# A change to a kernel

A Trainium2 kernel in Tile. Each change is traced through the code before it is run; then its result is given, and at the end why.

## The inputs

From the reference program:

~~~python
kernel_name = 'mk_cond_resid_d2_seqx_r4_6b2098'
_drawn_inputs = setup_inputs
def setup_inputs(seed: int=0):
    np.random.seed(seed)
    _w = jnp.asarray
    def _rec_inputs():
        import jax
        import jax.numpy as jnp
        _rk = jax.random.key(seed)
        x = -0.0003929 + 0.9999 * jax.random.normal(jax.random.fold_in(_rk, 1), (128, 64, 256), jnp.float32)
        _lenS = 64 - jax.random.randint(jax.random.fold_in(_rk, 7), (128,), 0, max(1, 64 // 4) + 1, jnp.int32)
        _lenS2 = 64 - jax.random.randint(jax.random.fold_in(_rk, 8), (128,), 0, max(1, 64 // 4) + 1, jnp.int32)
        itok_B_0_2 = jax.random.randint(jax.random.fold_in(_rk, 11), (128,), 0, 3, jnp.int32)
        condB_zX = jax.random.uniform(jax.random.fold_in(_rk, 12), (128,), jnp.float32, 0.0, 0.983423)
        condB_zY = jax.random.uniform(jax.random.fold_in(_rk, 13), (128,), jnp.float32, 0.0, 0.979075)
        condB_zR = jax.random.uniform(jax.random.fold_in(_rk, 14), (128,), jnp.float32, 0.0, 0.9968)
        return (x, itok_B_0_2, condB_zX, condB_zY, condB_zR)
    x, itok_B_0_2, condB_zX, condB_zY, condB_zR = _rec_inputs()
    def _L0_cond_setup():
        import jax, jax.numpy as jnp
        import numpy as np
        B, S, D, F, E = (8, 512, 256, 1024, 5)
        def _dense(x, wi_, wo_):
            return jax.nn.relu(x @ wi_) @ wo_
        key = jax.random.key(seed)
        ks = jax.random.split(key, 9)
        sc = 0.02
        return {'hidden_states': jax.random.normal(ks[0], (B, S, D), jnp.float32), 'type_label': jax.random.randint(ks[1], (B,), 0, E, jnp.int32), 'wi': jax.random.normal(ks[2], (E, D, F), jnp.float32) * sc, 'wo': jax.random.normal(ks[3], (E, F, D), jnp.float32) * sc, 'swi': jax.random.normal(ks[4], (2, D, F), jnp.float32) * sc, 'swo': jax.random.normal(ks[5], (2, F, D), jnp.float32) * sc, 'g1': jax.random.normal(ks[6], (3 * D, D), jnp.float32) * sc, 'g2': jax.random.normal(ks[7], (D, 3), jnp.float32) * sc}
    _L0_cond_all = _L0_cond_setup()
    _L0_cond_in = {k: v for k, v in _L0_cond_all.items() if k in ('wi', 'wo', 'swi', 'swo', 'g1', 'g2')}
    del _L0_cond_all
    def _L1_cond_setup():
        import jax, jax.numpy as jnp
        import numpy as np
        key = jax.random.key(seed)
        k1, k2, k3, k4 = jax.random.split(key, 4)
        B, H, W = (64, 256, 256)
        return {'y': jax.random.uniform(k1, (B, H, W), dtype=jnp.float32), 'zX': jax.random.uniform(k2, (B, 1), dtype=jnp.float32), 'zY': jax.random.uniform(k3, (B, 1), dtype=jnp.float32), 'zR': jax.random.uniform(k4, (B, 1), dtype=jnp.float32), 'dx': 1, 'dy': 1}
    _L1_cond_all = _L1_cond_setup()
    _L1_cond_in = {k: v for k, v in _L1_cond_all.items() if k in ()}
    del _L1_cond_all
    return {'x': x, 'itok_B_0_2': itok_B_0_2, 'condB_zX': condB_zX, 'condB_zY': condB_zY, 'condB_zR': condB_zR, 'L0_cond_wi': _L0_cond_in['wi'], 'L0_cond_wo': _L0_cond_in['wo'], 'L0_cond_swi': _L0_cond_in['swi'], 'L0_cond_swo': _L0_cond_in['swo'], 'L0_cond_g1': _L0_cond_in['g1'], 'L0_cond_g2': _L0_cond_in['g2']}
def setup_inputs(seed=0):
    import zlib
    import numpy as np
    out = dict(_drawn_inputs(seed))
    spreads = {}
    factors = {'L0_cond_g1': 8.0, 'L0_cond_g2': 8.0}
    for name, (base, spread) in spreads.items():
        noise = np.random.default_rng([zlib.crc32(name.encode()), seed]).standard_normal(out[name].shape)
        drawn = base * np.exp(spread * noise) if base else spread * noise
        out[name] = jnp.asarray(drawn.astype(out[name].dtype))
    for name, factor in factors.items():
        out[name] = (out[name] * factor).astype(out[name].dtype)
    return out
~~~

## The kernel

This version passes the check below. Parts that the changes do not touch are left out, as marked.

~~~python
from contextlib import ExitStack
import concourse.bass as bass
import concourse.tile as tile
from concourse import mybir
from concourse._compat import with_exitstack
from concourse.masks import make_identity
F32 = mybir.dt.float32
F32R = mybir.dt.float32r
I32 = mybir.dt.int32
AF = mybir.ActivationFunctionType
ALU = mybir.AluOpType
AX = mybir.AxisListType
SP = mybir.EngineType.SP
P = 128
B, S, D, F = 128, 64, 256, 1024
NE = 5
NF = F // P
NQ = NF // 2
NB = 4
NU = B // NB + NE * (NB - 1) // NB
NSLOT = NU * NB
NBIG = (B // NB - NE + 2) // 2
NSURE = B // NB + 1 - 2 * NBIG
GROUPS = [(2 * NB * g, 2 * NB) for g in range(NBIG)] + [(u * NB, NB) for u in range(2 * NBIG, NU)]
NG = len(GROUPS)
NRUN = NBIG + NSURE
ST = 4
NT = S // ST
NP = NT // 2
N = ST * B
LAG = 2
NWARM = 8
A11, A12, A22, S1, S2, S3, S4 = range(7)
B11, B21, B22, T1, T2, T3, T4 = range(7)
@with_exitstack
def cond_resid_kernel(ctx: ExitStack, tc: tile.TileContext, xg, xs, xn, itok, z, we, ws, g1, g2, out):
    nc = tc.nc
    const = ctx.enter_context(tc.tile_pool(name="const", bufs=1))
    wpool = ctx.enter_context(tc.tile_pool(name="wpool", bufs=1))
    win = ctx.enter_context(tc.tile_pool(name="win", bufs=2))
    pool4 = ctx.enter_context(tc.tile_pool(name="pool4", bufs=25))
    small = ctx.enter_context(tc.tile_pool(name="small", bufs=16))
    opool = ctx.enter_context(tc.tile_pool(name="opool", bufs=4))
# ... lines 44 to 48 left out
    def psum(name):
        return ppool.tile([P, 512], F32, tag="ps", name=name)
    def seeded(name):
        return pseed.tile([P, 512], F32, tag="pb", name=name)
    def slot4(name, dtype=F32R):
        return pool4.tile([P, 2, 512], dtype, tag="t4", name=name)
    def slot2(name, dtype=F32):
        return small.tile([P, 512], dtype, tag="s2", name=name)
    def mm(out_ap, lhsT, rhs, start, stop):
        tc.keep_in_program_order(
            nc.tensor.matmul(out_ap, lhsT=lhsT, rhs=rhs, start=start, stop=stop, skip_group_check=True)
        )
    class Ordered:
        on = False
# ... lines 63 to 70 left out
    vec, act, gps = (Ordered(engine) for engine in (nc.vector, nc.scalar, nc.gpsimd))
    def in_order(on):
        Ordered.on = on
    def dma(dst, src):
        tc.keep_in_program_order(nc.sync.dma_start(dst, src))
# ... lines 76 to 78 left out
    wsr, wop, wip = {}, {}, {}
    def load_ws(u, c0=0, c1=512):
        if u not in wsr:
            wsr[u] = slot4(f"wsr{u}", F32)
        e, q = divmod(u, NQ)
        dma(wsr[u][:, :, c0:c1], ws[e, :, 2 * q : 2 * q + 2, c0:c1])
    def split_wo(u):
        wop[u] = wpool.tile([P, 2, 2, D], F32R, name=f"wo{u}")
        split(wop[u][:, :, 0, :], wop[u][:, :, 1, :], wsr[u][:, :, 256:512], vec)
    wsum = {}
    def sum_wi(u, eng):
        r = wsr[u]
        s = wsum[u] = slot2(f"wsum{u}")
        s1, s2, s3, s4 = (s[:, i * P : (i + 1) * P] for i in range(4))
        a11, a12, a21, a22 = (r[:, i, j * P : (j + 1) * P] for i in range(2) for j in range(2))
        eng.tensor_tensor(s1, a21, a22, ALU.add)
        eng.tensor_tensor(s2, s1, a11, ALU.subtract)
        eng.tensor_tensor(s3, a11, a21, ALU.subtract)
        eng.tensor_tensor(s4, a12, s2, ALU.subtract)
    def split_wi(u, parts=(0, 1)):
        r = wsr[u]
        if 0 in parts:
            wip[u] = win.tile([P, 2, 7, P], F32R, tag="w", name=f"wi{u}")
        w, a22 = wip[u], r[:, 1, P : 2 * P]
        blocks = ((A11, A22, r[:, 0, 0:256]), (A22, S1, a22)), ((S1, S4 + 1, wsum[u]),)
        for part in parts:
            for b0, b1, src in blocks[part]:
                dst = w[:, :, b0:b1, :].rearrange("p h b c -> p h (b c)")
                split(dst[:, 0, :], dst[:, 1, :], src, vec)
    def keep_wi(u):
        dma(wi_d[u], wip[u].bitcast(F32))
    def load_wi(n, q):
        u = (n % 2) * NQ + q
        w = win.tile([P, 2, 7, P], F32R, tag="w", name=f"wi{n}_{q}")
        dma(w.bitcast(F32), wi_d[u])
        wip[n * NQ + q] = w
    xraw, xop, xsum = {}, {}, {}
    def load_x(p, order=((0, 0), (1, 0), (0, 1), (1, 1))):
        for k, l in order:
            xraw[p, k, l] = slot2(f"xr{p}_{k}{l}")
            dma(xraw[p, k, l], xs[2 * p + l, :, k, :])
    def sum_x(p, i, eng):
        b11, b12, b21, b22 = (xraw[p, k, l] for k in range(2) for l in range(2))
        if i == T1:
            xsum[p, T1] = slot2(f"xt{p}_1")
            eng.tensor_tensor(xsum[p, T1], b12, b11, ALU.subtract)
        elif i == T2:
            xsum[p, T2] = slot2(f"xt{p}_2")
            eng.tensor_tensor(xsum[p, T2], b22, xsum[p, T1], ALU.subtract)
        elif i == T3:
            xsum[p, T3] = slot2(f"xt{p}_3")
            eng.tensor_tensor(xsum[p, T3], b22, b12, ALU.subtract)
        else:
            xsum[p, T4] = slot2(f"xt{p}_4")
            eng.tensor_tensor(xsum[p, T4], b21, xsum[p, T2], ALU.subtract)
    def split_x(p, i, eng):
        src = {B11: (0, 0), B21: (1, 0), B22: (1, 1)}
# ... lines 136 to 158 stand in the diff
    for i in range(2):
        pw = seeded(f"pm_idle{i}")
        for _ in range(NWARM // 2):
            mm(pw, idle[:, :P], idle, True, True)
    it_i = const.tile([P, 1], I32, name="it_i")
    nc.gpsimd.dma_start(it_i, itok)
    zt = const.tile([P, 3], F32, name="zt")
    g1t = opool.tile([P, ST + 2, D], F32, tag="yb", name="g1t")
    g2t = const.tile([P, 2, 3], F32, name="g2t")
    ident = const.tile([P, P], F32, name="ident")
    tab = const.tile([1, NSLOT + NU + 1], I32, name="tab")
    gidx = const.tile([P, NT], I32, name="gidx")
    gone = const.tile([P, 1], I32, name="gone")
    def order_batches():
        make_identity(nc, ident)
        tri = const.tile([P, P], F32, name="tri")
        gps.memset(tri, 1.0)
        gps.affine_select(
            out=tri, in_=tri, compare_op=ALU.is_gt, fill=0.0, base=0, pattern=[[1, P]], channel_multiplier=-1
        )
        ones = const.tile([P, P], F32, name="ones")
        gps.memset(ones, 1.0)
        io_i = const.tile([P, NSLOT], I32, name="io_i")
        gps.iota(io_i, pattern=[[1, NSLOT]], base=0, channel_multiplier=0)
        io = const.tile([P, NSLOT], F32, name="io")
        vec.tensor_copy(io, io_i)
        bc_i = const.tile([P, 1], I32, name="bc_i")
        gps.iota(bc_i, pattern=[[0, 1]], base=0, channel_multiplier=1)
        bc = const.tile([P, 1], F32, name="bc")
        vec.tensor_copy(bc, bc_i)
        it = const.tile([P, 1], F32, name="it")
        vec.tensor_copy(it, it_i)
        vec.tensor_scalar(it, it, 0.0, float(NE - 1), ALU.max, ALU.min)
        oh = const.tile([P, NE], F32, name="oh")
        vec.tensor_scalar(oh, io[:, :NE], it, None, ALU.is_equal)
        yield
        pm = psum("pm_cnt")
        mm(pm[:, 0:NE], tri, oh, True, True)
        mm(pm[:, NE : 2 * NE], ones, oh, True, True)
        rank = const.tile([P, NE], F32, name="rank")
        vec.tensor_copy(rank, pm[:, 0:NE])
        cnt = const.tile([P, NE], I32, name="cnt")
        vec.tensor_scalar(cnt, pm[:, NE : 2 * NE], float(NB - 1), None, ALU.add)
        cntb = const.tile([P, NE], I32, name="cntb")
        vec.tensor_scalar(cntb, cnt, -NB, None, ALU.bitwise_and)
        pad = const.tile([P, NE], F32, name="pad")
        vec.tensor_copy(pad, cntb)
        vec.tensor_scalar(cntb, cntb, -2 * NB, None, ALU.bitwise_and)
        big = const.tile([P, NE], F32, name="big")
        vec.tensor_copy(big, cntb)
        vec.tensor_sub(pad, pad, big)
        base = const.tile([P, 2 * NE + 1], F32, name="base")
        vec.memset(base, 0.0)
        for e in range(2 * NE):
            size = (big if e < NE else pad)[:, e % NE : e % NE + 1]
            vec.tensor_add(base[:, e + 1 : e + 2], base[:, e : e + 1], size)
        inbig = const.tile([P, NE], F32, name="inbig")
        vec.tensor_tensor(inbig, rank, big, ALU.is_lt)
        shift = const.tile([P, NE], F32, name="shift")
        vec.tensor_sub(shift, base[:, NE : 2 * NE], big)
        vec.tensor_add(rank, rank, shift)
        vec.tensor_sub(shift, base[:, 0:NE], shift)
        vec.tensor_mul(shift, shift, inbig)
        vec.tensor_add(rank, rank, shift)
        vec.tensor_mul(rank, rank, oh)
        slot = const.tile([P, 1], F32, name="slot")
        vec.tensor_reduce(slot, rank, AX.X, ALU.add)
        gf = const.tile([P, NT], F32, name="gf")
        slot16 = const.tile([P, 1], F32, name="slot16")
        vec.tensor_scalar(slot16, slot, float(NT), None, ALU.mult)
        vec.tensor_scalar(gf, io[:, :NT], slot16, None, ALU.add)
        vec.tensor_copy(gidx, gf)
# ... lines 231 to 257 stand in the diff
            dma(eo_d[r : r + n, :], zero[:n, :])
    graw, gw, gxr, gx, gval = {}, {}, {}, {}, {}
    def group_tile(g, shape, dtype, name):
        pool, tag = (pool4, "t4") if g < NBIG else (small, "s2")
        return pool.tile(shape, dtype, tag=tag, name=name)
    def load_group_x(g):
        skip = "the table's entries are bounded on the chip"
        s0, n = GROUPS[g]
        xr = group_tile(g, [P, n, 2 * S], F32, f"gxr{g}")
        for j0 in range(0, n, NB):
            _, vals = nc.values_load_multi_w_load_instructions(
                tab[0:1, s0 + j0 : s0 + j0 + NB], engines=(SP,), min_val=0, max_val=B - 1,
                skip_runtime_bounds_check_because=skip,
            )
            for j in range(NB):
                dma(xr[:, j0 + j, :], xg[bass.ds(vals[j], 1), :, :].rearrange("o p k -> p (o k)"))
        gxr[g] = xr
    def group_expert(g):
        s0 = GROUPS[g][0] // NB
        gval[g] = nc.values_load(
            tab[0:1, NSLOT + s0 : NSLOT + s0 + 1], engines=(SP,), min_val=0, max_val=NE - 1,
            skip_runtime_bounds_check_because="the table's entries are bounded on the chip",
        )
    def load_group_w(g):
        group_expert(g)
        for h in range(NQ):
            r = slot4(f"gwr{g}_{h}", F32)
            dma(r, we[bass.ds(gval[g], 1), :, 2 * h : 2 * h + 2, :].rearrange("o p f c -> p (o f) c"))
# ... lines 286 to 289 left out
    def load_first_group():
        load_group_x(0)
        group_expert(0)
        for f in range(NF):
            graw[0, f] = slot2(f"gwr0_{f}")
            dma(graw[0, f], we[bass.ds(gval[0], 1), :, f, :].rearrange("o p c -> p (o c)"))
    def split_group_x(g):
        hi = group_tile(g, [P, 2, GROUPS[g][1], S], F32R, f"gxh{g}")
        lo = group_tile(g, [P, 2, GROUPS[g][1], S], F32R, f"gxl{g}")
        src = gxr.pop(g).rearrange("p j (k s) -> p k j s", k=2)
        act.activation(hi, src, AF.Copy)
        gps.tensor_tensor(lo, src, hi.bitcast(F32), ALU.subtract)
# ... lines 302 to 307 left out
    wgt = const.tile([P, 3], F32, name="wgt")
    cz = const.tile([P, 3], F32, name="cz")
    gate_in = {}
    def gather(dst, src, idx):
        nc.gpsimd.indirect_dma_start(
            out=dst, out_offset=None, in_=src, in_offset=bass.IndirectOffsetOnAxis(ap=idx, axis=0)
        )
    def load_eo(t):
        eot[t] = pool4.tile([P, ST * D], F32, tag="t4", name=f"eo{t}")
        gather(eot[t], eo_d[:, :], gidx[:, t : t + 1])
    def load_y(t):
        yb[t] = opool.tile([P, ST + 2, D], F32, tag="yb", name=f"yb{t}")
        dma(yb[t][:, 2:, :], xn[:, t * ST : (t + 1) * ST, :])
    def load_gate():
        eog = small.tile([P, D], F32, tag="s2", name="eog")
        gather(eog, eo_d.rearrange("r (s d) -> (r s) d", d=D)[:, :], gone)
        gate_in["eo"] = eog
    def gate_shared():
        g = gate_in["s"] = small.tile([P, 4, P], F32, tag="s2", name="gis")
        pt = psum("pt_s")
        for i in range(4):
            tc.keep_in_program_order(
                nc.tensor.transpose(
                    pt[:, i * P : (i + 1) * P], sh[0, i // 2][:, 0, (i % 2) * P : (i % 2 + 1) * P], ident
                )
            )
        vec.tensor_copy(g.rearrange("p i c -> p (i c)"), pt)
    def gate_expert():
        g = gate_in["e"] = small.tile([P, 2, P], F32, tag="s2", name="gie")
        pt = psum("pt_e")
        for i in range(2):
            tc.keep_in_program_order(
# ... lines 340 to 353 stand in the diff
            mm(pl[:, 0:3], gate_in["h"][:, m, :], g2t[:, m, :], m == 0, m == 1)
        nmx = const.tile([P, 1], F32, name="nmx")
        lg = const.tile([P, 3], F32, name="lg")
        vec.tensor_copy(lg, pl[:, 0:3])
        vec.tensor_reduce(nmx, lg, AX.X, ALU.max)
        vec.tensor_scalar(nmx, nmx, -1.0, None, ALU.mult)
        act.activation(lg, lg, AF.Exp, bias=nmx)
        sm = const.tile([P, 1], F32, name="sm")
        vec.tensor_reduce(sm, lg, AX.X, ALU.add)
        vec.reciprocal(sm, sm)
        vec.tensor_scalar(wgt, lg, sm, None, ALU.mult)
    def step_factors():
        vec.tensor_add(cz[:, 0:1], zt[:, 0:1], zt[:, 1:2])
        vec.tensor_scalar(cz[:, 0:1], cz[:, 0:1], -2.0, 1.0, ALU.mult, ALU.add)
        vec.tensor_add(cz[:, 0:1], cz[:, 0:1], zt[:, 2:3])
        vec.tensor_scalar(cz[:, 1:2], zt[:, 2:3], -1.0, None, ALU.mult)
        vec.tensor_scalar(cz[:, 2:3], zt[:, 1:2], 2.0, None, ALU.mult)
    def add_y(t, src, j, rows):
        y = yb[t][:, 2 + rows[0] : 2 + rows[-1] + 1, :]
        vec.scalar_tensor_tensor(y, src, wgt[:, j : j + 1], y, ALU.mult, ALU.add)
    def start_y(t, half):
        e = eot[t].rearrange("p (s d) -> p s d", d=D)
        add_y(t, e[:, 2 * half : 2 * half + 2, :], 0, (2 * half, 2 * half + 1))
    def halo(t):
        if t == 0:
            act.activation(yb[0][:, 1:2, :], yb[0][:, 3:4, :], AF.Copy)
        else:
            act.activation(yb[t][:, 0:2, :], yb[t - 1][:, ST : ST + 2, :], AF.Copy)
    dif = {}
    def half_rows(t, half):
        if t == 0:
            return (2, 2) if half == 0 else (4, 1)
        if t == NT - 1:
            return (1, 2) if half == 0 else (3, 1)
        return (1 + 2 * half, 2)
    def edges(dst, c, eng):
        if eng is act:
            act.activation(dst[..., 0 : D : D - 1], c[..., 1 : D - 1 : D - 3], AF.Copy, scale=2.0)
        else:
            eng.tensor_scalar(dst[..., 0 : D : D - 1], c[..., 1 : D - 1 : D - 3], 2.0, None, ALU.mult)
    def diffuse_a(t, half, eng=gps, edge=gps):
        y = yb[t]
        r0, n = half_rows(t, half)
        c = y[:, r0 : r0 + n, :]
# ... lines 398 to 405 stand in the diff
        if step == 0:
            vec.tensor_mul(q, q, c)
        elif step == 1:
            vec.scalar_tensor_tensor(q, a, zt[:, 0:1], q, ALU.mult, ALU.add)
        else:
            vec.scalar_tensor_tensor(q, b, zt[:, 1:2], q, ALU.mult, ALU.add)
            diffuse_end(t, half)
    def diffuse_end(t, half):
        a, b, q, c = dif.pop((t, half))
        r0, n = half_rows(t, half)
        s0 = ST * t + r0 - 2
        dma(out[:, s0 : s0 + n, :], q)
    ha, hb, accs, late = {}, {}, {}, []
    def product(dst, w, i, x, start, stop):
        for j, (wp, xp) in enumerate(((0, 0), (0, 1), (1, 0))):
            mm(dst, w[:, wp, i, :], x[:, xp, :], start and j == 0, stop and j == 2)
    def hidden(store, key, src):
        h = slot4(f"h{key[0]}_{key[1]}{'ab'[store is hb]}")
        act.activation(h[:, 0, :], src, AF.Relu)
        vec.scalar_tensor_tensor(h[:, 1, :], src, 0.0, h[:, 0, :].bitcast(F32), ALU.max, ALU.subtract)
        store[key] = h
    def run(work):
        for w in work:
            w()
    def finish_late():
        run(late)
        late.clear()
    def unit(n, q, gaps, hooks):
# ... lines 434 to 436 left out
        pa = psum(f"pa{n}_{q}")
        pb = seeded(f"pb{n}_{q}")
        product(pa, w, A11, xop[p, B11], True, False)
        act.activation(pb, pa, AF.Copy)
        finish_late()
        run(gaps[0])
        run(hooks[0])
        product(pb, w, S2, xop[p, T2], False, False)
        product(pa, w, A12, xop[p, B21], False, True)
        u2 = slot2(f"u2_{n}_{q}")
        act.activation(u2, pb, AF.Copy)
        hidden(ha, (n, f), pa)
        run(gaps[1])
        run(hooks[1])
        product(pb, w, S3, xop[p, T3], False, False)
        pd = psum(f"pd{n}_{q}")
        product(pd, w, S1, xop[p, T1], True, False)
        u3 = slot2(f"u3_{n}_{q}")
        act.activation(u3, pb, AF.Copy)
        c22 = slot2(f"c22_{n}_{q}")
        vec.tensor_tensor(c22, pd, u3, ALU.add)
        run(gaps[2])
        run(hooks[2])
        product(pb, w, A22, xop[p, T4], False, True)
        product(pd, w, S4, xop[p, B22], False, True)
        hidden(hb, (n, f + 1), c22)
        hidden(ha, (n, f + 1), pb)
        vec.tensor_tensor(pd, pd, u2, ALU.add)
        late.append(lambda: hidden(hb, (n, f), pd))
        run(hooks[3])
# ... lines 467 to 470 left out
    def plain_tile(n, q, l, w, x, bank, apart=False):
        ps = [bank(f"pu{n}_{q}{l}{f}") for f in range(2)]
        todo = [(k, j, wp, xp) for k in range(2) for j, (wp, xp) in enumerate(((0, 0), (0, 1), (1, 0)))]
        order = [(f, *t) for f in range(2) for t in todo] if apart else [(f, *t) for t in todo for f in range(2)]
        for f, k, j, wp, xp in order:
            mm(ps[f], w[:, wp, f, k * P : (k + 1) * P], x[k][:, xp, :], k + j == 0, k == 1 and j == 2)
        return [lambda f=f: hidden((ha, hb)[l], (n, 2 * q + f), ps[f]) for f in range(2)]
    def plain_units():
        x12 = slot4("x12")
        w = []
        def weights(u):
            w.append(plain_weights(u, wsr[u]))
        def tile(u, l, bank=psum):
            return plain_tile(0, u, l, w[u], (xop[0, B11], xop[0, B21]) if l == 0 else (x12, xop[0, B22]), bank)
        split_x(0, B11, vec)
        weights(0)
# ... lines 487 to 508 stand in the diff
        p, e = divmod(n, 2)
        store = (ha, hb)[l]
        def one(f):
            key = n, l, i
            if key not in accs:
                accs[key] = ppool.tile([P, 2, D], F32, tag="ps", name=f"acc{n}_{l}{i}")
            h, wo = store[n, f], wop[e * NQ + f // 2][:, f % 2, :, :]
            cols = slice(i * P, (i + 1) * P)
            if wide and n == 2 * NP - 1:
                for j in range(2):
                    mm(accs[key][:, 0, :], h[:, 0, cols], wo[:, j, :], f == 0 and j == 0, False)
            elif wide:
                mm(accs[key], h[:, 0, cols], wo, f == 0, False)
            else:
                mm(accs[key][:, 0, :], h[:, 1, cols], wo[:, 0, :], False, f == NF - 1)
# ... lines 524 to 533 left out
    def evacuate(n, l, i):
# ... lines 535 to 537 left out
        if p == 0:
            if (t, e) not in sh:
                sh[t, e] = pool4.tile([P, ST, D], F32, tag="t4", name=f"sh{t}_{e}")
# ... lines 541 to 543 left out
        else:
            for half in (0,) if n == 2 * NP - 1 else (1, 0):
                add_y(t, acc[:, half, :], 1 + e, (i, i))
    def shared_item(n, before, bg):
        last, first = n == 2 * NP - 1, n == 0
        for q in range(NQ):
# ... lines 550 to 558 left out
            if first and q == 0:
                plain_units()
            elif last and q == NQ - 1:
                end_unit(n, gaps, hooks)
            elif not first or q > 1:
# ... lines 564 to 567 left out
        run(row_work(n, 1, 0, range(NF - 2), True))
        finish_late()
        run(wide)
        run(narrow)
        run(bg.get((NQ, 0), []))
        rest = row_work(n, 1, 0, (NF - 2, NF - 1), True)
        w1, _ = tile_b(n, (1,))
        run(rest + w1 + tile_b(n, (0, 1))[1])
        run(bg.get((NQ, 1), []))
        return tile_b(n, (2, 3))
    last_raw, last_op = {}, {}
    def load_last(n):
        q, p = NQ - 1, n // 2
        last_raw["w"] = slot4("w_last", F32)
        dma(last_raw["w"][:, :, 0:256], ws[n % 2, :, 2 * q : 2 * q + 2, 0:256])
        last_raw["x"] = slot2("x_last")
        dma(last_raw["x"], xs[2 * p + 1, :, 0, :])
    def split_last_w(n):
        last_op["w"] = plain_weights("_last", last_raw["w"])
    def split_last_x(n):
        x = last_op["x"] = slot4("x12_last")
        split(x[:, 0, :], x[:, 1, :], last_raw["x"], vec)
    def diagonals():
        d = slot2("diag")
        last_op["d"] = [d[:, i * P : (i + 1) * P] for i in range(3)]
        for dst, f in zip(last_op["d"], (zt[:, 0:1], zt[:, 1:2], cz[:, 0:1])):
            act.activation(dst, ident, AF.Copy, scale=f)
# ... lines 595 to 601 stand in the diff
            run(g)
        for h in hooks:
            run(h)
# ... lines 605 to 618 stand in the diff
            if i == 0:
                for step in range(3):
                    diffuse_b(t - 1, 1, step)
        diffuse_a(t, 0, vec, act)
        for step in range(3):
            diffuse_b(t, 0, step)
        for i in range(2, ST):
            if i == ST - 1:
                diffuse_a(t, 1, vec, act)
                for step in range(3):
                    diffuse_b(t, 1, step)
            run(row_work(n, 1, i, range(NF), True))
            run(row_work(n, 1, i, range(NF), False))
        r = ST
        dx, dy, dc = last_op["d"]
        lin = psum("lin")[:, 0:D]
        mm(lin, dc, y[:, r, :], True, False)
        mm(lin[:, 1:D], dx, y[:, r, 0 : D - 1], False, False)
        mm(lin[:, 0 : D - 1], dx, y[:, r, 1:D], False, False)
        mm(lin[:, 0 : D : D - 1], dx, y[:, r, 1 : D - 1 : D - 3], False, False)
        mm(lin, dy, y[:, r - 1, :], False, False)
# ... lines 640 to 648 stand in the diff
        nc.scalar.dma_start(out[:, S - 1, :], q)
        vec.scalar_tensor_tensor(sq, y[:, r, :], cz[:, 1:2], y[:, r, :], ALU.mult, ALU.mult)
        vec.tensor_tensor(sq, lin, sq, ALU.add)
        nc.sync.dma_start(out[:, S - 2, :], sq)
    hbuf, gacc, total = {}, {}, []
    def up(g, f):
        w, (xh, xl), cols = gw[g, f], gx[g], GROUPS[g][1] * S
        ps = (seeded if f % 2 and cols == 512 else psum)(f"up{g}_{f}")
        todo = [(k, wp, xx) for k in range(2) for wp, xx in ((0, xh), (0, xl), (1, xh))]
        for i, (k, wp, xx) in enumerate(todo):
            mm(ps[:, :cols], w[:, wp, k * P : (k + 1) * P], xx[:, k, :], i == 0, i == len(todo) - 1)
        hi = slot2(f"gh{g}_{f}", F32R)
        lo = slot2(f"gl{g}_{f}", F32R) if cols == 512 else hi[:, 256:512]
# ... lines 662 to 666 left out
    def down(g, fs):
# ... lines 668 to 670 left out
        if fs[0] == 0:
            gacc[g] = [ppool.tile([P, 2, D], F32, tag="ps", name=f"gacc{g}_{i}") for i in range(m)]
        for i in range(m):
            for j, f in enumerate(fs):
                mm(gacc[g][i], h[j][0][:, i * P : (i + 1) * P], w[j][:, :, 256:512], f == 0, False)
        for i in range(m):
            for j, f in enumerate(fs):
                mm(gacc[g][i][:, 0, :], h[j][1][:, i * P : (i + 1) * P], w[j][:, 0, 256:512], False, f == NF - 1)
# ... lines 679 to 682 left out
    def store_group(g, i):
        acc = gacc[g][i]
        o = small.tile([P, D], F32, tag="s2", name=f"ge{g}_{i}")
        if g < NRUN - 1:
# ... lines 687 to 689 left out
            both = small.tile([P, 2, D], F32, tag="s2", name=f"gb{g}_{i}")
# ... lines 691 to 698 left out
    def ahead(g, f):
        if g >= NRUN:
            return
        if f == 0:
# ... lines 703 to 708 left out
            if g + 1 < NRUN:
# ... lines 710 to 712 left out
            if g == NRUN - 2:
                load_x(1)
            if g == NRUN - 1:
                load_wi(2, 0)
                load_wi(2, 1)
        if f == 6 and NBIG <= g + 1 < NRUN - 1:
# ... lines 719 to 721 left out
        if g + 1 < NRUN:
# ... lines 723 to 725 left out
        elif f < 7:
            if f < 4:
                sum_x(1, T1 + f, gps)
            split_x(1, (B11, B21, T2, T3, T1, T4, B22)[f], vec)
    def stream(g0, g1):
        steps = [(g, tuple(range(f, f + LAG))) for g in range(g0, g1) for f in range(0, NF, LAG)]
        for i in range(len(steps) + 1):
            if i < len(steps):
                for f in steps[i][1]:
                    ahead(steps[i][0], f)
                    up(steps[i][0], f)
            if i >= 1:
                down(*steps[i - 1])
    def join(*parts):
        bg = {}
        for part in parts:
            for k, v in part.items():
                bg.setdefault(k, []).extend(v)
        return bg
    def at(k, *work):
        return {divmod(k, 4): list(work)}
    FIRST = 4
# ... lines 748 to 759 stand in the diff
    ordering = order_batches()
# ... lines 761 to 785 stand in the diff
    )
    wide, narrow = shared_item(1, left, bg)
# ... lines 788 to 800 stand in the diff
            for q in range(NQ)
            if n * NQ + q + 2 < 2 * NP * NQ - 1
        }
    def next_x(p):
        if p == NP:
            return {}
        s = {i: [lambda i=i: sum_x(p, i, gps)] for i in (T1, T2, T3, T4)}
        x = {i: [lambda i=i: split_x(p, i, gps if i in (B11, B21, B22) else vec)] for i in range(7)}
        return {
            (1, 0): [lambda: load_x(p)],
            (2, 0): s[T1] + s[T2],
            (2, 1): s[T3],
            (2, 2): s[T4] + x[B11],
            (2, 3): x[T2] + x[B21],
            (3, 0): x[T3],
            (3, 1): x[T1],
# ... lines 817 to 842 stand in the diff
    for p in range(1, NP):
        ta, tb = 2 * p, 2 * p + 1
# ... lines 845 to 880 stand in the diff
            else:
                parts.append(diffusion(ta - 1, 2))
                parts.append(next_x(p + 1))
            if n == 2 * NP - 1:
                parts.append(at(4, lambda: load_last(n)))
                parts.append(at(8, lambda: split_last_w(n)))
                parts.append(at(9, lambda: split_last_x(n)))
                parts.append(at(10, diagonals))
                parts.append(at(12, lambda: halo(ta)))
            left = shared_item(n, left, join(*parts))
def kernel(x, itok_B_0_2, condB_zX, condB_zY, condB_zR, L0_cond_wi, L0_cond_wo, L0_cond_swi, L0_cond_swo, L0_cond_g1, L0_cond_g2):
# ... lines 892 to 895 left out
    def weights(wi, wo):
# ... lines 897 to 899 left out
        b = wo.reshape(e, NF, P, D).transpose(0, 2, 1, 3)
        return np.ascontiguousarray(np.concatenate([a, b], axis=-1))
    arrays = {
        "xg": np.ascontiguousarray(x.reshape(B, S, 2, P).transpose(0, 3, 2, 1)).reshape(B, P, 2 * S),
        "xs": np.ascontiguousarray(x.reshape(B, NT, ST, 2, P).transpose(1, 4, 3, 2, 0)).reshape(NT, P, 2, ST * B),
# ... lines 905 to 909 left out
        "g1": np.ascontiguousarray(np.asarray(L0_cond_g1).reshape(6, P, D).transpose(1, 0, 2)),
        "g2": np.ascontiguousarray(np.asarray(L0_cond_g2).reshape(2, P, 3).transpose(1, 0, 2)),
# ... lines 912 to 917 left out
    args.append(nc.dram_tensor("y_out", (B, S, D), F32, kind="ExternalOutput").ap())
# ... lines 919 to 922 left out
~~~

## The check

Each version is built for the chip and then run in the instruction-level simulator with its race detector on. The run must end, and the outputs must be finite and agree with the reference within bounds. A version can fail by a data race, a semaphore race, a deadlock, NaN or inf, wrong values, a read of memory that it has not written, or a refusal by the build. The simulator fills memory that was never written with NaN and refuses most reads of bytes that still belong to an earlier tile. Tile gives a tile its slot at its first write; tiles of one tag take their slots in the order in which the code first writes them, while other ready work may be reordered; a deadlock over slots is found when the kernel is built.

## Change 1, to the kernel above

~~~diff
--- before.py
+++ after.py
@@ -136,23 +136,25 @@
         src = xraw[(p,) + src[i]] if i in src else xsum[p, i]
         x = xop[p, i] = slot4(f"x{p}_{i}")
         split(x[:, 0, :], x[:, 1, :], src, eng)
-    def load_behind(u, c0, c1):
+    def behind(first, dst, load):
+        gps.tensor_copy(dst[..., 0:1], first[..., 0:1])
+        load()
+    def load_ws_behind(first, u, c0, c1):
         if u not in wsr:
             wsr[u] = slot4(f"wsr{u}", F32)
-        gps.tensor_copy(wsr[u][:, 0, c0 : c0 + 1], xraw[0, 0, 0][:, 0:1])
-        load_ws(u, c0, c1)
+        behind(first, wsr[u][:, 0, c0:c1], lambda: load_ws(u, c0, c1))
     load_x(0, ((0, 0),))
     load_ws(0, 0, 256)
     load_x(0, ((1, 0),))
-    for l in range(2):
-        for k in range(2):
-            if l == 1:
-                xraw[0, k, l] = slot2(f"xr0_{k}{l}")
-                gps.tensor_copy(xraw[0, k, l][:, 0:1], xraw[0, 0, 0][:, 0:1])
-                dma(xraw[0, k, l], xs[l, :, k, :])
-    load_behind(0, 256, 512)
-    load_behind(1, 0, 512)
-    load_behind(2, 0, 512)
+    b11 = xraw[0, 0, 0]
+    for k in range(2):
+        xraw[0, k, 1] = slot2(f"xr0_{k}1")
+        behind(b11, xraw[0, k, 1], lambda: dma(xraw[0, k, 1], xs[1, :, k, :]))
+    load_ws_behind(b11, 1, 0, 256)
+    load_ws_behind(xraw[0, 0, 1], 0, 256, 512)
+    load_ws_behind(xraw[0, 0, 1], 1, 256, 512)
+    load_ws_behind(xraw[0, 1, 1], 2, 0, 512)
+    load_ws_behind(wsr[1][:, 0, 0:256], 3, 0, 512)
     in_order(True)
     idle = small.tile([P, 512], mybir.dt.bfloat16, tag="s2", name="idle")
     vec.memset(idle, 0.0)
@@ -231,27 +233,30 @@
         vec.tensor_scalar(gone, gf[:, 0:1], float(ST), None, ALU.mult)
         own = const.tile([P, NSLOT], F32, name="own")
         vec.tensor_scalar(own, io, slot, None, ALU.is_equal)
+        vec.memset(tab, 0)
         yield
         pm3 = psum("pm_perm")
         mm(pm3[0:1, 0:NSLOT], bc, own, True, True)
-        vec.memset(tab, 0)
         vec.tensor_copy(tab[:, 0:NSLOT], pm3[0:1, 0:NSLOT])
+        yield
         first = io[0:1, :].rearrange("p (g j) -> p g j", j=NB)[:, :, 0:1].rearrange("p g j -> p (g j)")
         ge = [const.tile([1, NU], F32, name=f"ge{i}") for i in range(2)]
+        cmp = const.tile([1, NU, NE - 1], F32, name="cmp")
+        for i in range(2):
+            b = base[0:1, i * NE + 1 : i * NE + NE]
+            vec.tensor_tensor(
+                cmp, first.unsqueeze(2).to_broadcast([1, NU, NE - 1]), b.unsqueeze(1).to_broadcast([1, NU, NE - 1]),
+                ALU.is_ge,
+            )
+            vec.tensor_reduce(ge[i], cmp, AX.X, ALU.add)
         gt = const.tile([1, NU], F32, name="gt")
-        vec.tensor_scalar(ge[0], first, base[0:1, 1:2], None, ALU.is_ge)
-        vec.tensor_scalar(ge[1], first, base[0:1, NE : NE + 1], float(NE - 1), ALU.is_lt, ALU.mult)
-        for e in range(2, NE):
-            vec.tensor_scalar(gt, first, base[0:1, e : e + 1], None, ALU.is_ge)
-            vec.tensor_add(ge[0], ge[0], gt)
-        for e in range(NE + 1, 2 * NE):
-            vec.tensor_scalar(gt, first, base[0:1, e : e + 1], None, ALU.is_ge)
-            vec.tensor_add(ge[1], ge[1], gt)
+        vec.tensor_scalar(gt, first, base[0:1, NE : NE + 1], float(NE - 1), ALU.is_lt, ALU.mult)
+        vec.tensor_add(ge[1], ge[1], gt)
         vec.tensor_tensor(tab[:, NSLOT : NSLOT + NU], ge[0], ge[1], ALU.min)
         vec.tensor_copy(tab[:, NSLOT + NU :], base[0:1, 2 * NE :])
     def clear_spare():
         zero = pool4.tile([P, ST * D], F32, tag="t4", name="zero")
-        vec.memset(zero, 0.0)
+        gps.memset(zero, 0.0)
         r0, r1 = GROUPS[NRUN][0] * NT, NSLOT * NT
         for r in range(r0, r1, P):
             n = min(P, r1 - r)
@@ -340,14 +345,21 @@
                 nc.tensor.transpose(pt[:, i * P : (i + 1) * P], gate_in["eo"][:, i * P : (i + 1) * P], ident)
             )
         vec.tensor_copy(g.rearrange("p i c -> p (i c)"), pt[:, 0 : 2 * P])
-    def gate_hidden():
+    def gate_hidden(src, blocks, name):
+        ph = psum(name)
+        for m in range(2):
+            for i, block in enumerate(blocks):
+                rhs = gate_in[src][:, i, :]
+                mm(ph[:, m * P : (m + 1) * P], g1t[:, block, m * P : (m + 1) * P], rhs, i == 0, i == len(blocks) - 1)
+        return ph[:, 0 : 2 * P]
+    def gate_hidden_s():
+        gate_in["hs"] = small.tile([P, 2 * P], F32, tag="s2", name="ghs")
+        vec.tensor_copy(gate_in["hs"], gate_hidden("s", range(2, 6), "pgs"))
+    def gate_hidden_e():
         gh = gate_in["h"] = small.tile([P, 2, P], F32, tag="s2", name="gh")
-        ph = psum("pgh")
-        src = [gate_in["e"][:, i, :] for i in range(2)] + [gate_in["s"][:, i, :] for i in range(4)]
-        for m in range(2):
-            for i in range(6):
-                mm(ph[:, m * P : (m + 1) * P], g1t[:, i, m * P : (m + 1) * P], src[i], i == 0, i == 5)
-        vec.tensor_scalar(gh.rearrange("p m c -> p (m c)"), ph[:, 0 : 2 * P], 0.0, None, ALU.max)
+        flat = gh.rearrange("p m c -> p (m c)")
+        vec.tensor_tensor(flat, gate_hidden("e", range(2), "pge"), gate_in["hs"], ALU.add)
+        vec.tensor_scalar(flat, flat, 0.0, None, ALU.max)
     def gate_weights():
         pl = psum("pl")
         for m in range(2):
@@ -398,8 +410,8 @@
         a, b, q = (small.tile([P, 2, D], F32, tag="s2", name=f"l{k}{t}_{r0}") for k in "abq")
         dif[t, half] = a[:, :n, :], b[:, :n, :], q[:, :n, :], c
         act.activation(q[:, :n, :], c, AF.Identity, bias=cz[:, 0:1], scale=cz[:, 1:2])
+        eng.tensor_tensor(a[:, :n, 1 : D - 1], c[:, :, 0 : D - 2], c[:, :, 2:D], ALU.add)
         edges(a[:, :n, :], c, edge)
-        eng.tensor_tensor(a[:, :n, 1 : D - 1], c[:, :, 0 : D - 2], c[:, :, 2:D], ALU.add)
         eng.tensor_tensor(b[:, :n, :], y[:, r0 - 1 : r0 - 1 + n, :], y[:, r0 + 1 : r0 + 1 + n, :], ALU.add)
     def diffuse_b(t, half, step):
         a, b, q, c = dif[t, half]
@@ -487,22 +499,24 @@
         split_x(0, B21, vec)
         split(x12[:, 0, :], x12[:, 1, :], xraw[0, 0, 1], vec)
         split_x(0, B22, vec)
+        run(tile(0, 0))
         weights(1)
-        run(tile(0, 0))
+        for i in (T1, T2):
+            sum_x(0, i, vec)
+        run(tile(0, 1))
         split_wo(0)
-        run(tile(0, 1))
-        sum_x(0, T1, vec)
+        sum_wi(2, gps)
         wide, narrow = tile_a(0, 0)
         run(tile(1, 0))
-        for i in (T2, T3, T4):
-            sum_x(0, i, vec)
         run(wide)
         split_wo(1)
-        sum_wi(2, vec)
-        split_wi(2)
+        split_wi(2, (0,))
+        split_x(0, T2, vec)
+        split_wi(2, (1,))
         keep_wi(2)
+        for i in (T3, T4):
+            sum_x(0, i, vec)
         run(tile(1, 1, seeded))
-        split_x(0, T2, vec)
         split_x(0, T3, vec)
         run(narrow)
     def row_work(n, l, i, fs, wide):
@@ -595,7 +609,7 @@
     def end_unit(n, gaps, hooks):
         p, t, q = n // 2, NT - 1, NQ - 1
         y, w = yb[t], last_op["w"]
-        out_a = plain_tile(n, q, 0, w, (xop[p, B11], xop[p, B21]), psum, True)
+        out_a = plain_tile(n, q, 0, w, (xop[p, B11], xop[p, B21]), seeded, True)
         finish_late()
         run(out_a)
         for g in gaps:
@@ -605,14 +619,14 @@
         wide, narrow = tile_a(n, q)
         run(wide)
         run(narrow)
-        halo(t)
         diffuse_a(t - 1, 0, vec, act)
-        run(plain_tile(n, q, 1, w, (last_op["x"], xop[p, B22]), seeded, True))
+        run(plain_tile(n, q, 1, w, (last_op["x"], xop[p, B22]), psum, True))
         for i in range(2):
             run(row_work(n, 1, i, range(NF - 2), True))
         for step in range(3):
             diffuse_b(t - 1, 0, step)
         diffuse_a(t - 1, 1, vec, act)
+        halo(t)
         for i in range(2):
             run(row_work(n, 1, i, (NF - 2, NF - 1), True))
             run(row_work(n, 1, i, range(NF), False))
@@ -640,9 +654,9 @@
         mm(lin, dy, y[:, r + 1, :], False, True)
         sq, a, q = (small.tile([P, D], F32, tag="s2", name=f"end_{k}") for k in "saq")
         c = y[:, r + 1, :]
+        vec.tensor_tensor(a[:, 1 : D - 1], c[:, 0 : D - 2], c[:, 2:D], ALU.add)
         act.activation(q, c, AF.Identity, bias=cz[:, 0:1], scale=cz[:, 1:2])
         edges(a, c, act)
-        vec.tensor_tensor(a[:, 1 : D - 1], c[:, 0 : D - 2], c[:, 2:D], ALU.add)
         vec.tensor_mul(q, q, c)
         vec.scalar_tensor_tensor(q, a, zt[:, 0:1], q, ALU.mult, ALU.add)
         vec.scalar_tensor_tensor(q, y[:, r, :], cz[:, 2:3], q, ALU.mult, ALU.add)
@@ -748,12 +762,12 @@
     def prepare(u, k):
         return join(
             at(k, lambda: sum_wi(u, gps)),
-            at(k + 1, lambda: split_wo(u)),
             at(k + 2, lambda: split_wi(u, (0,))),
             at(k + 3, lambda: split_wi(u, (1,)), lambda: keep_wi(u)),
+            at(k + 4, lambda: split_wo(u)),
         )
     def again(u):
-        sum_wi(u, gps)
+        sum_wi(u, vec)
         split_wi(u)
         keep_wi(u)
         wip.pop(u)
@@ -761,25 +775,24 @@
     def order():
         next(ordering, None)
     bg = join(
-        at(8, lambda: split_x(0, T1, vec), lambda: load_ws(3)),
-        at(9, lambda: split_x(0, T4, vec), lambda: split_wo(2)),
-        at(10, lambda: load_ws(4)),
+        at(8, lambda: split_x(0, T1, vec), lambda: split_x(0, T4, vec), lambda: load_ws(4)),
         prepare(3, 8),
-        at(12, order),
-        at(13, lambda: load_ws(5)),
-        at(16, lambda: sum_wi(4, gps), lambda: split_wo(4), lambda: split_wi(4), lambda: keep_wi(4)),
+        at(10, lambda: split_wo(2)),
+        at(11, lambda: load_ws(5)),
+        at(14, order),
+        at(16, lambda: sum_wi(4, vec), lambda: split_wi(4), lambda: keep_wi(4)),
         at(17, lambda: again(0), order),
     )
     left = shared_item(0, ([], []), bg)
     bg = join(
-        at(0, lambda: load_ws(6)),
+        at(0, lambda: load_ws(6), lambda: split_wo(4)),
         prepare(5, 0),
-        at(4, lambda: load_ws(7)),
+        at(3, lambda: load_ws(7)),
         prepare(6, 4),
-        at(7, order),
-        at(8, clear_spare, lambda: dma(g1t, g1), lambda: dma(g2t, g2)),
+        at(6, order),
         prepare(7, 8),
-        at(9, lambda: dma(zt, z)),
+        at(8, order, lambda: dma(zt, z)),
+        at(10, clear_spare, lambda: dma(g1t, g1), lambda: dma(g2t, g2)),
         at(12, load_first_group),
         at(16, lambda: split_group_x(0), *(lambda f=f: split_group_w(0, f) for f in range(FIRST))),
         at(17, lambda: again(1)),
@@ -788,13 +801,17 @@
     run(wide + narrow)
     in_order(False)
     stream(0, NRUN)
-    for g in range(NRUN, NG):
+    def spare(g):
+        if g == NG:
+            return
         with tc.If(total[0] > GROUPS[g][0]):
             load_group(g)
             split_group_x(g)
             for f in range(NF):
                 split_group_w(g, f)
             stream(g, g + 1)
+            spare(g + 1)
+    spare(NRUN)
     def ahead_w(n):
         return {
             (q, 3): [lambda m=n + (q + 2) // NQ, r=(q + 2) % NQ: load_wi(m, r)]
@@ -817,26 +834,25 @@
             (3, 2): x[T4],
             (3, 3): x[B22],
         }
-    def diffusion(t, k, halves=(0, 1)):
-        parts = []
-        for j, half in enumerate(halves):
-            i = k + 3 * j
-            if half == 0:
-                parts.append(at(i, lambda: halo(t)))
+    def diffusion(t, k, with_halo=True, second=3, steps=(0, 1, 2)):
+        parts = [at(k, lambda: halo(t))] if with_halo else []
+        for half in range(2):
+            i = k + second * half
             parts.append(at(i, lambda half=half: diffuse_a(t, half)))
             for step in range(3):
-                parts.append(at(i + 2 + step, lambda half=half, step=step: diffuse_b(t, half, step)))
+                parts.append(at(i + 2 + steps[step] * half + step * (1 - half), lambda half=half, step=step: diffuse_b(t, half, step)))
         return join(*parts)
     def starts(t, k, apart=1):
         return join(*(at(k + apart * half, lambda half=half: start_y(t, half)) for half in range(2)))
     def sums(t, k):
-        work = [lambda half=half: start_y(t, half) for half in range(2)]
+        work = []
         for j in range(2):
             for half in range(2):
                 rows = 2 * half, 2 * half + 1
                 work.append(
                     lambda j=j, rows=rows: add_y(t, sh[t, j][:, rows[0] : rows[1] + 1, :], 1 + j, rows)
                 )
+        work += [lambda half=half: start_y(t, half) for half in range(2)]
         return join(*(at(k + i, w) for i, w in enumerate(work)))
     in_order(True)
     left = [], []
@@ -845,36 +861,40 @@
         for e in range(2):
             n = 2 * p + e
             parts = [ahead_w(n)]
-            loads = {t: [lambda t=t: load_y(t), lambda t=t: load_eo(t)] for t in (ta, tb)}
             if n == 2:
                 load_gate()
-                parts.append(at(0, *loads[ta], *loads[tb]))
-                parts.append(at(1, gate_shared))
-                parts.append(at(4, step_factors, lambda: load_y(0)))
-                parts.append(at(10, gate_expert))
-                parts.append(at(13, gate_hidden))
-                parts.append(at(14, gate_weights))
-                parts.append(starts(ta, 15, 0))
-                parts.append(at(16, lambda: load_y(1)))
-                parts.append(starts(tb, 16, 0))
-                parts.append(at(17, *(lambda t=t: load_eo(t) for t in range(2))))
+                parts.append(at(0, gate_shared))
+                parts.append(at(1, gate_hidden_s))
+                parts.append(at(4, lambda: load_y(0)))
+                parts.append(at(5, step_factors))
+                parts.append(at(4, gate_expert))
+                parts.append(at(6, gate_hidden_e, lambda: load_y(2)))
+                parts.append(at(8, lambda: load_eo(0)))
+                parts.append(at(9, lambda: load_y(3)))
+                parts.append(at(10, gate_weights))
+                parts.append(sums(0, 11))
+                parts.append(at(12, lambda: load_eo(2)))
+                parts.append(at(13, lambda: load_y(1)))
+                parts.append(starts(ta, 17, 0))
             elif n == 3:
-                parts.append(sums(0, 2))
-                parts.append(sums(1, 8))
+                parts.append(at(0, lambda: load_eo(3), lambda: load_eo(1)))
+                parts.append(sums(1, 1))
+                parts.append(starts(tb, 5))
+                parts.append(diffusion(0, 7, True, 7, (0, 1, 1)))
+                parts.append(at(12, lambda: halo(1)))
                 parts.append(next_x(2))
             elif n == 4:
-                parts.append(at(0, *loads[ta]))
-                parts.append(diffusion(0, 0))
-                parts.append(diffusion(1, 6))
-                parts.append(at(11, *loads[tb]))
+                parts.append(at(2, lambda: load_y(4)))
+                parts.append(diffusion(1, 0, False))
+                parts.append(at(6, lambda: load_eo(4)))
+                parts.append(diffusion(2, 6))
+                parts.append(at(9, lambda: load_y(5)))
+                parts.append(at(11, lambda: load_eo(5)))
                 parts.append(starts(ta, 14))
                 parts.append(starts(tb, 16, 0))
-            elif n == 5:
-                parts.append(diffusion(2, 0))
-                parts.append(diffusion(3, 6))
-                parts.append(next_x(3))
             elif e == 0:
-                parts.append(at(0, *loads[ta], *loads[tb]))
+                parts.append(at(0, lambda t=ta: load_y(t), lambda t=ta: load_eo(t)))
+                parts.append(at(4, lambda t=tb: load_y(t), lambda t=tb: load_eo(t)))
                 parts.append(diffusion(ta - 2, 2))
                 parts.append(starts(ta, 10))
                 parts.append(starts(tb, 13))
~~~

### Trace

1. Hunks in order, no judgement.
 - Start: `behind`/`load_ws_behind` place a one-column GpSimd copy before each load; `wsr[3]` is loaded here (tag t4).
 - `order_batches`: `memset(tab)` moves earlier, a third `yield` is added, and a new `cmp` [1, 35, 4] is reduced along X.
 - `clear_spare`: the memset moves to `gps`.
 - Gate: `gate_hidden` is split into `_s` and `_e`, with a new s2 tile `ghs`.
 - `diffuse_a` and the end block: `edges` follows the inner add.
 - `plain_units`: reordered.
 - `end_unit`: bank pools are swapped and `halo(t)` comes later.
 - `prepare`, both `bg` tables: new times; `again`: its `sum_wi` moves to `vec`.
 - Spare groups: nested `tc.If`.
 - `diffusion`, `sums` and the n = 2..6 schedules: loads (tags yb, t4) at new k.

2. Start loads. Do the lambdas bind late? `behind` calls `load()` at once, so k is 0, then 1. Every `first` has its load issued before: `xraw[0,0,0]`; `xraw[0,0,1]` by the loop; `xraw[0,1,1]` by its second trip; `wsr[1]` columns 0:256 by `load_ws_behind(b11, 1, 0, 256)`. Each copied column lies inside the range the following DMA overwrites: `wsr[0]` column 256 in 256:512, `wsr[3]` column 0 in 0:512. The SP queue waits on a copy that waits only on an older DMA, so there is no cycle.

3. Generator calls. Three yields make four segments. `order` now stands at k = 14 and 17 of item 0 and at 6 and 8 of item 1: four calls. The table is finished at k 8, and `load_first_group`, which reads `tab`, is at 12. The counts agree.

4. Expert table. For i=0, `base[0:1, 1:5]` gives e = 1..4, as the old first term plus its loop. For i=1, columns 6..9 match the old `range(NE + 1, 2 * NE)`, and `gt` now holds the `is_lt` times 4 term, added once. `cmp` is [1,35,4], both broadcasts have that shape, and X leaves 35 values for `ge[i]`. All operands are SBUF at partition 0 and F32. The Trainium skill does not speak of the broadcast helpers; nothing printed contradicts them.

5. Space, since const grows.
 - pool4: 25·4096 = 102400.
 - small: 16·2048 = 32768.
 - win: 2·7168 = 14336.
 - opool: 4·6144 = 24576.
 - wpool: 8·4096 = 32768.
 - Subtotal: 206848.
 - Printed const tiles at 32-byte granularity: ident, tri, ones 1536; io_i, io, own 1728; tab 704; gidx, gf, base 192; ge, gt 480; 22 small ones 704; together 5344. `cmp` adds 576.
 - Total: 212768.

 The Trainium skill's SBUF page gives about 208 KiB usable, 212992 bytes. That leaves hardly any margin. Left-out lines could hold more tiles, so this stays a small residual risk.

6. `plain_units`. `weights(1)` precedes `tile(1, 0)`. `sum_x` T1 and T2 precede `split_x(0, T2)`; T3 and T4 precede `split_x(0, T3)`. `wsum[2]` is written before `split_wi(2, (1,))`. T1 and T4 are split at k 8, which `unit` runs as hook 0 before their products. `split_wo(0)` precedes `tile_a(0, 0)` and `split_wo(1)` precedes the end of the block.

7. Is any `wop[u]` late? In `unit`, `hidden(ha, (n, f + 1), pb)` comes after gap 2, so row work on unit q cannot precede k = 4q+3. `wop[2]` is at 10 against 11, and `wop[3]` at 12 against 15. In item 1, wop 4 is at 0, 5 at 4, 6 at 8 and 7 at 12, against 3, 7, 11 and 15. Each comes first.

8. t4 slots, item 1 near k 3–4. Worst case with the left tile unfinished: 8 old hb, 7 x, wsr 1, 5, 6, 7, two `sh`, three new h, and the late hb makes 25. That is the pool's 25, and `split_wo(5)` frees one right after; no further first write stands between. The hook lines that run `left` are left out; any of it run earlier lowers the count. In items 2 and 3 the eo tiles come later than before and overlap fewer `sh`, so pressure falls.

9. win tag. wi4 at item 0 k16 reuses a slot whose unit q2 ended at 11. wi0 at 17 follows wi3's last product. In item 1, wi5 at 2 takes wi0's slot, and wi6 at 6 takes wi4's after q0.

10. Gate. Blocks 2..5 pair with "s" 0..3, and blocks 0..1 with "e", as before. Each m group finishes before the next start clears the bank's bits, so no open sum is lost. The add has one PSUM input and one SBUF input. `g1t` is loaded in item 1 k10 and last read at n=2 k6; `gate_weights` at 10 precedes `sums(0, 11)`.

11. yb tag, four slots. Order: g1t, y0, y2, y3, y1.
 - y1 at n=2 k13 needs g1t free: last read at k6.
 - y4 at n=4 k2 needs y0: its second half runs at n=3 k14, 16, 17, 17, and `halo(1)` at 12.
 - y5 at n=4 k9 needs y1: `diffusion(1, 0, False)` ends at 7 and `halo(2)` is at 6.
 - y6 at n=6 k0 needs y2: `halo(3)` is at n=5 k2.
 - y7 at n=6 k4 needs y3: `halo(4)` is at n=6 k2.

 No load waits on work placed after it.

12. Completeness of y. y0: shared adds at 11..14, expert adds at 15 and 16, `load_eo(0)` at 8. y1: 1..6 at n=3, before `halo(1)`. y2: expert add at n=2 k17, diffused at n=4 k6; in the regular branch tile 4 is diffused at n=6 k2, the same phase. y3 starts at n=3 k5 and 6, after `load_eo(3)` at 0. Largest k is 17, which `bg.get((NQ, 1), [])` runs. In the half=1 arithmetic steps 1 and 2 share k 17, appended in step order.

13. s2, sixteen slots. n=3 peaks near k 10: raw 3, sums 4, diffusion 3, unit 3, total 13. n=4 has six diffusion tiles and no `next_x`.

14. `edges` writes columns 0 and D-1, and the add writes 1..D-2: disjoint, both before `diffuse_b`. `halo(t)` in `end_unit` moves past t-1's work, which reads `yb[t-1]` only; `diffuse_a(t, 0, ...)`, which needs those rows, follows.

15. Seeded banks. `pb` depends on set has_written bits, because VectorE and ScalarE writes leave the bits alone, as the Trainium skill's PSUM page states. `plain_tile` writes all 512 columns, so a start restores every bit; no `unit` uses `pb` after `end_unit` anyway. `tile(1, 1, seeded)` already interleaves two such banks, so two exist. The second tile's two psum banks are drained by `hidden` before the row work takes new ones.

16. Spare groups. NRUN = 19 and NG = 21, with starts 132 and 136. `total > 136` implies `total > 132`, so nesting executes the same groups; the zeroed rows 2112..2239 are still cleared by `gps.memset` and its DMA.

17. Weighing. No certain fault appears. The riskiest new access is `load_y(4)` into y0's slot, closed by `halo(1)` at 12 and the (0, 1, 1) steps ending at 17 of n=3. Residual risks are the thin space margin and the 25-slot peak with unseen lines. The forecast is a pass.

Verdict before the run: it passes the check (chance of passing: 82 in 100).

### Result

The version deadlocked.

~~~text
DeadlockException: Deadlock detected!
Tile wi2_2_5738 (needed by I-5739, InstDMACopy from kernel.py::75) is waiting for a slot of tag 'w' of pool 'win' (bufs=2); all of that tag's slots are held by wi2_0_5146, wi2_1_5148.
Tile gwr19_0_5323 (needed by I-5319, BassTileConditionalBlock from kernel.py::807) is waiting for a slot of tag 't4' of pool 'pool4' (bufs=25); only 11 of that tag's slots are held (by sh0_0_477, sh0_1_1002, sh1_0_524, sh1_1_1052, x1_0_5152, x1_1_5167, x1_2_5270, x1_3_5236, x1_4_5198, x1_5_5213, x1_6_5249), but this control-flow block can't start until as many are free as its body uses.
If the tiles on a line above must be live at the same time, raise bufs= for their tag or give some of them another tag.
  line 939, in kernel: with tile.TileContext(nc) as tc:
~~~

## Trying a fix

The second line names the stopper: `gwr19_0` belongs to the `tc.If` body of group 19, which cannot start until its `t4` needs are free. Eleven of 25 slots are held (four `sh`, seven `x1`), all read only in items 2 and 3 after the block, so 14 is the limit. One group takes four `gwr` tiles and, likely, eight split weights: 12. The change's `spare(g + 1)` puts group 20 inside that body, likely making 24. `wi2_2` is a consequence: `wi2_0` and `wi2_1` are freed by item 2 behind the block. Step 16 compared conditions, not slots. One repair is to keep each body to one group's tiles. Sibling blocks do that; more `bufs` would not fit the thin margin counted in step 5. No other printed block nests.

~~~diff
--- before.py
+++ after.py
@@ -802,7 +802,5 @@
     in_order(False)
     stream(0, NRUN)
-    def spare(g):
-        if g == NG:
-            return
+    for g in range(NRUN, NG):
         with tc.If(total[0] > GROUPS[g][0]):
             load_group(g)
@@ -811,6 +809,4 @@
                 split_group_w(g, f)
             stream(g, g + 1)
-            spare(g + 1)
-    spare(NRUN)
     def ahead_w(n):
         return {
~~~

Each conditional body again asks for one group's slots, likely 12 against the 14 free, as in the version that passed with the same eleven tiles held. Group 20's block starts after group 19's has returned its slots. No new tile or access is added. The risk left is a second fault hidden behind the block, in the moved loads and gate work of items 2 to 4 or in `end_unit`; the counts there leave room, so a pass is likely. Chance of passing: 80 in 100.

The patched version passed the check.

The run confirms that taking `spare(g + 1)` out of the body removes the deadlock; the patched version was not run on a chip. It does not prove 12 or 24 slots: the eight split weights per group are a guess at left-out lines. The patch cures the fault for the check. It gives up one part of the change, the skipped second test when the first fails; the other hunks stay.

## Why change 1 failed

The deciding rule stands in the message: a control-flow block cannot start until as many slots are free as its body uses. An inner `tc.If` is part of that body, as the passing patch bears out. The `sh` tiles that the block waits for are released only by work behind the gate, which gathers from the `eo_d` that the block writes, so waiting cannot help. Before the change the loop `for g in range(NRUN, NG):` made sibling blocks, each asking for its own group's slots alone.

On a chip. The build stops while the instructions are being ordered, so no program exists and nothing reaches a chip.

The trace in hindsight. Step 16 stopped short. It derives "nesting executes the same groups" from `total > 136` implying `total > 132`, which is true. That settles which groups run, but not what the scheduler must reserve before the block starts.

No step counted the slots needed at `tc.If`. Step 8 counted `t4` only inside item 1, and its "pressure falls" covers items 2 and 3, skipping the spare groups between them. Its "the eo tiles come later than before" is also false for `eo0`, whose load moves from k 17 to k 8 of n = 2; that error did not decide the result.

The printed code allowed most of the count: `ahead` calls `split_x(1, ...)` in the last sure group, so the seven `xop[1, i]` are live at the block beside the `sh` tiles, and `load_group_w` adds four slots per group. The body of `load_group` and the slots of `gw` rest on left-out lines. The slices that `up` takes from `gw`, and those of `w` in `down`, whose source is left out, point to a full `t4` tile each.

Step 17 therefore ranked a `yb` reuse and a thin space margin above the fault. The patched version keeps `cmp` and the changed `yb` schedule, and it builds and passes, so neither of those was a failure in this check.

To carry over. When a change nests one `tc.If` inside another, enlarges a block's body or keeps more tiles live across it, add up the slots of each tag that the whole body uses, inner blocks included. Compare the sum, counted as at most `bufs`, with `bufs` minus the tiles that stay live across the block and that its body does not use.
